# A change to a kernel

A Trainium2 kernel in Tile. Each change is traced through the code before it is run; then its result is given, and at the end why.

## The inputs

From the reference program:

~~~python
kernel_name = 'mk_decoder_preln_d2_seqx_r4_3fa9d4'
~~~

The reference program's inputs, by name, type and shape:

~~~text
x: float32 [32, 100, 256]
ctx_512: float32 [32, 361, 128]
L0_attn_Wq: float32 [16, 256, 64]
L0_attn_Wk: float32 [16, 256, 64]
L0_attn_Wv: float32 [16, 256, 64]
L0_attn_Wo: float32 [16, 64, 256]
L0_attn_bq: float32 [16, 64]
L0_attn_bk: float32 [16, 64]
L0_attn_bv: float32 [16, 64]
L0_attn_bo: float32 [256]
L0_xattn_Wq: float32 [256, 256]
L0_xattn_Wkv: float32 [512, 128]
L0_xattn_Wo: float32 [256, 256]
L0_ffn_gate_w: float32 [256, 8]
L0_ffn_Wg: float32 [8, 256, 704]
L0_ffn_Wu: float32 [8, 256, 704]
L0_ffn_Wd: float32 [8, 704, 256]
L0_ffn_Sg: float32 [256, 352]
L0_ffn_Su: float32 [256, 352]
L0_ffn_Sd: float32 [352, 256]
L1_attn_W1: float32 [256, 768]
L1_attn_b1: float32 [768]
L1_attn_W2: float32 [256, 256]
L1_attn_b2: float32 [256]
L1_xattn_Wq: float32 [256, 1024]
L1_xattn_Wk: float32 [128, 1024]
L1_xattn_Wv: float32 [128, 1024]
L1_xattn_Wo: float32 [1024, 256]
L1_xattn_bo: float32 [256]
L1_ffn_gate_weight: float32 [64, 256]
L1_ffn_e_bias: float32 [64]
L1_ffn_w1: float32 [64, 128, 256]
L1_ffn_w2: float32 [64, 256, 128]
L1_ffn_w3: float32 [64, 128, 256]
L1_ffn_shared_gate: float32 [256, 256]
L1_ffn_shared_up: float32 [256, 256]
L1_ffn_shared_down: float32 [256, 256]
~~~

## The kernel

This version passes the check below. Parts that the changes do not touch are left out, as marked.

~~~python
from contextlib import ExitStack
import concourse.bass as bass
import concourse.tile as tile
from concourse import mybir
from concourse._compat import with_exitstack
from concourse.masks import make_identity
F32 = mybir.dt.float32
I32 = mybir.dt.int32
U32 = mybir.dt.uint32
AF = mybir.ActivationFunctionType
ALU = mybir.AluOpType
AX = mybir.AxisListType
P = 128
NB = 32
T = 100
NT = NB * T
D = 256
NK = D // P
H = 16
L = 361
KC = 121
NKC = 3
LP = KC * NKC
CD = 128
E0, I0, IS0 = 8, 704, 352
E1, F1, FS1 = 64, 128, 256
TOPK, NG, TG, CAP = 8, 8, 4, 256
SCALE1 = 2.5
EPS = 1e-5
LOW = -3.0e38
class Kernel:
    def __init__(self, ctx, tc, a):
        self.ctx, self.tc, self.nc, self.a = ctx, tc, tc.nc, a
        nc = tc.nc
        self.n_evac = 0
        self.const = ctx.enter_context(tc.tile_pool(name="const", bufs=1))
        self.wts = ctx.enter_context(tc.tile_pool(name="wts", bufs=1))
        self.ps = ctx.enter_context(
            tc.tile_pool(name="ps", bufs=1, space=bass.MemoryType.PSUM)
        )
        self.x = self.const.tile([T, NB, D], F32, tag="x", name="x_sb")
        xd = a["x"].rearrange("b t d -> t b d")
        for g in range(8):
            nc.sync.dma_start(self.x[:, 4 * g : 4 * g + 4, :], xd[:, 4 * g : 4 * g + 4, :])
        self.xnT = self.const.tile([P, NK, NT], F32, tag="xnT", name="xnT")
        self.ident = self.const.tile([P, P], F32, tag="ident", name="ident")
        make_identity(nc, self.ident)
    def bank(self, tag, bufs):
        return self.ps.tile([P, 512], F32, tag=tag, name=f"ps_{tag}", bufs=bufs)
    def bank_s(self):
        return self.bank("s", 3)
    def bank_t(self):
        return self.bank("t", 2)
    def bank_m(self):
        return self.bank("m", 2)
    def bank_z(self):
        return self.bank("z", 1)
    def evac(self, out, in_, act_of=2):
        self.n_evac += 1
        if act_of and self.n_evac % act_of == 0:
            self.nc.scalar.copy(out, in_)
        else:
            self.nc.vector.tensor_copy(out, in_)
    def mm(self, out, pairs):
        n = len(pairs)
        for i, (l, r) in enumerate(pairs):
            self.nc.tensor.matmul(out, lhsT=l, rhs=r, start=(i == 0), stop=(i == n - 1))
    def row_bias(self, pool, src, n, tag):
        t = pool.tile([P, n], F32, tag=tag, name=tag)
        self.nc.sync.dma_start(t, src.partition_broadcast(P))
        return t
    def mid(self, ap, n):
        p, f = ap.shape
        return ap.unsqueeze(1).to_broadcast([p, n, f])
    def last(self, ap, n):
        shape = list(ap.shape) + [n]
        return ap.unsqueeze(len(shape) - 1).to_broadcast(shape)
    def tri(self, pool, name, pattern, mult, on, off, base=0):
        t = pool.tile([T, T], F32, tag=name, name=name)
        self.nc.gpsimd.memset(t, on)
        self.nc.gpsimd.affine_select(
            out=t, in_=t, compare_op=ALU.is_ge, fill=off, base=base,
            pattern=[[pattern, T]], channel_multiplier=mult,
        )
        return t
    def layernorm(self, ph, bias=None, keep=None):
        nc, x = self.nc, self.x
        with self.tc.tile_pool(name=f"ln{ph}", bufs=1) as lp:
            st = lp.tile([T, NB, 6], F32, tag="st", name="st")
            mv = lp.tile([T, NB, 2], F32, tag="mv", name="mv")
            rstd = lp.tile([T, NB], F32, tag="rstd", name="rstd")
            G = 8
            for g in range(0, NB, G):
                gs = slice(g, g + G)
                for b in range(g, g + G):
                    nc.vector.bn_stats(st[:, b, :], x[:, b, :])
                    nc.vector.bn_aggr(mv[:, b, :], st[:, b, :])
                nc.vector.tensor_scalar_add(rstd[:, gs], mv[:, gs, 1], EPS)
                nc.scalar.activation(rstd[:, gs], rstd[:, gs], AF.Sqrt)
                nc.vector.reciprocal(rstd[:, gs], rstd[:, gs])
                for b in range(g, g + G, 2):
                    xn = lp.tile([T, 2, D], F32, tag="xn", name="xn", bufs=3)
                    for j in range(2):
                        nc.vector.tensor_scalar(
                            xn[:, j, :], x[:, b + j, :], mv[:, b + j, 0:1], rstd[:, b + j : b + j + 1],
                            ALU.subtract, ALU.mult,
                        )
                        if bias is not None:
                            nc.gpsimd.tensor_tensor(
                                x[:, b + j, :], x[:, b + j, :], bias[:T, :], ALU.add
                            )
                    if keep is not None:
                        nc.sync.dma_start(
                            keep[b * T : (b + 2) * T, :].rearrange("(j t) d -> t j d", t=T), xn
                        )
                    pt = self.bank_t()[:, : NK * 2 * T].rearrange("p (k c) -> p k c", k=NK)
                    for k in range(NK):
                        for j in range(2):
                            nc.tensor.transpose(
                                pt[:, k, j * T : (j + 1) * T],
                                xn[:, j, k * P : (k + 1) * P], self.ident[:T, :T],
                            )
                    self.evac(self.xnT[:, :, b * T : (b + 2) * T], pt)
    def xn_of(self, k, b, n=1):
        return self.xnT[:, k, b * T : (b + n) * T]
    def scaled(self, pool, zT, pz, rz):
        nc = self.nc
        n = rz.shape[2]
        pt = self.bank_t()[:, : 4 * T].rearrange("p (c t) -> p c t", c=4)
        by_row = pool.tile([T, 4, n, P // n], F32, tag="by_row", name="by_row", bufs=2)
        nc.gpsimd.tensor_copy(by_row, self.last(rz, P // n))
        for c in range(4):
            nc.tensor.transpose(
                pt[:, c, :], by_row[:, c].rearrange("p h d -> p (h d)"), self.ident[:T, :T]
            )
        rT = pool.tile([P, 4, T], F32, tag="rT", name="rT", bufs=2)
        nc.scalar.copy(rT, pt)
        nc.vector.tensor_tensor(zT, pz, rT, ALU.mult)
    def out_proj(self, b, zT, wo):
        nc = self.nc
        po = self.bank_m()[:T, :D]
        self.mm(po, [(zT[:, c, :], wo[:, c, :]) for c in range(zT.shape[1])])
        nc.vector.tensor_tensor(self.x[:, b, :], po, self.x[:, b, :], ALU.add)
    def l0_attn(self):
        nc, tc, a = self.nc, self.tc, self.a
        with ExitStack() as st:
            wp = self.wts
            w = wp.tile([P, 8192], F32, tag="wA", name="wA0")
            wq, wk, wv, wo = (w[:, i * 2048 : (i + 1) * 2048] for i in range(4))
            wq, wk, wv = (v.rearrange("p (k n) -> p k n", k=NK) for v in (wq, wk, wv))
            wo = wo.rearrange("p (c n) -> p c n", c=8)
            for t, n in ((wq, "wq0"), (wk, "wk0"), (wv, "wv0"), (wo, "wo0")):
                nc.sync.dma_start(t, a[n].rearrange("(k p) n -> p k n", p=P))
            cp = st.enter_context(tc.tile_pool(name="c0a", bufs=1))
            pool = st.enter_context(tc.tile_pool(name="p0a", bufs=2))
            bqk = cp.tile([P, 2, 8], F32, tag="bqk", name="bqk")
            nc.sync.dma_start(bqk[:, 0, :], a["bq0"])
            nc.sync.dma_start(bqk[:, 1, :], a["bk0"])
            bv = self.row_bias(cp, a["bv0"], 1024, "bv")
            bo = self.row_bias(cp, a["bo0"], D, "bo")
            keep = self.tri(cp, "keep", -1, 1, 1.0, 0.0)
            neg = self.tri(cp, "neg", -1, 1, 0.0, -100000.0)
            self.layernorm("0a", bias=bo)
            for b0 in range(0, NB, 2):
                qkT = []
                for s, ws in enumerate((wq, wk)):
                    t = pool.tile([P, 8, 2 * T], F32, tag=f"qk{s}", name=f"qk{s}")
                    for c in range(0, 8, 2):
                        pm = self.bank_m()[:, : 4 * T].rearrange("p (c t) -> p c t", c=2)
                        for j in range(2):
                            self.mm(pm[:, j, :], [
                                (ws[:, k, (c + j) * P : (c + j + 1) * P], self.xn_of(k, b0, 2))
                                for k in range(NK)
                            ])
                        for j in range(2):
                            if j:
                                nc.scalar.activation(
                                    t[:, c + j, :], pm[:, j, :], AF.Identity, bias=bqk[:, s, c + j : c + j + 1]
                                )
                            else:
# ... lines 181 to 186 left out
    def l0_attn_batch(self, pool, b, at, qT, kT, wv, bv, wo, keep, neg):
        nc = self.nc
        cols = slice(at, at + T)
        v = pool.tile([T, 1024], F32, tag="v", name="v")
# ... lines 191 to 196 left out
        zT = pool.tile([P, 8, T], F32, tag="zT", name="zT")
        for g in range(2):
            s = pool.tile([T, 2, 4, T], F32, tag="s", name="s", bufs=3)
# ... lines 200 to 209 left out
            m = pool.tile([T, 8], F32, tag="m", name="m", bufs=3)
# ... lines 211 to 213 left out
            rz = pool.tile([T, 8], F32, tag="rz", name="rz", bufs=3)
# ... lines 215 to 217 left out
            for j in range(2):
# ... lines 219 to 221 left out
                sT = pool.tile([T, 4, T], F32, tag="sT", name="sT", bufs=3)
# ... lines 223 to 231 left out
    def xattn_probs(self, b):
        self.pe = [b.tile([T, LP], F32, tag=f"pe{i}", name=f"pe{i}") for i in range(4)]
        for t in self.pe:
            self.nc.gpsimd.memset(t[:, L:], 0.0)
        self.n_pe = 0
    def padded_values(self, pool, n, p, chunks):
        vs = [pool.tile([p, chunks, H * 32], F32, tag=f"v{i}", name=f"v{i}") for i in range(n)]
        for v in vs:
            self.nc.gpsimd.memset(v, 0.0)
        return vs
    def unpadded(self, v):
        return v.rearrange("p (h d) -> p h d", h=H)[:, :, :16]
    def xattn_batch(self, pool, q_of, k_of, v, rows, zT):
        nc = self.nc
        per = P // rows
        sums = pool.tile([T, H], F32, tag="sums", name="sums")
        e, eT, pz = {}, {}, {}
        def scores(h):
            ps = self.bank_s()[:T, :L]
            self.mm(ps, [(q_of(h), k_of(h))])
            m = pool.tile([T, 1], F32, tag="m", name="m", bufs=4)
            nc.vector.tensor_reduce(m, ps, AX.X, ALU.max, negate=True)
            e[h] = self.pe[self.n_pe % len(self.pe)]
            self.n_pe += 1
            nc.scalar.activation(e[h][:, :L], ps, AF.Exp, bias=m, accum_out=sums[:, h : h + 1])
        def turn(h):
            pt = self.bank_t()[:KC, : NKC * T].rearrange("p (c t) -> p c t", c=NKC)
            for c in range(NKC):
                nc.tensor.transpose(pt[:, c, :], e[h][:, c * KC : (c + 1) * KC], self.ident[:T, :T])
            eT[h] = pool.tile([KC, NKC, T], F32, tag="eT", name="eT", bufs=4)
            self.evac(eT[h], pt, 3)
        def values(h):
# ... lines 264 to 272 left out
            rz = pool.tile([T, 4, per], F32, tag="rz", name="rz")
# ... lines 274 to 281 left out
    def l0_xattn(self):
        nc, tc, a = self.nc, self.tc, self.a
        with ExitStack() as st:
            w = self.wts.tile([P, 3584], F32, tag="wB", name="wB0")
# ... lines 286 to 292 left out
            cp = st.enter_context(tc.tile_pool(name="c0x", bufs=1))
            self.xattn_probs(cp)
            vs = self.padded_values(cp, 3, KC, NKC)
            pool = st.enter_context(tc.tile_pool(name="p0x", bufs=2))
            self.layernorm("0x")
            for b0 in range(0, NB, 4):
                qT = pool.tile([P, 4, 4 * T], F32, tag="qT", name="qT")
# ... lines 300 to 303 left out
                for b in range(b0, b0 + 4):
                    cT = pool.tile([CD, LP], F32, tag="cT", name="cT", bufs=3)
                    nc.sync.dma_start(cT, a["ctxT"][:, b, :])
                    kT = pool.tile([P, 4, L], F32, tag="kT", name="kT")
# ... lines 308 to 318 left out
                    zT = pool.tile([P, 4, T], F32, tag="zT", name="zT")
# ... lines 320 to 326 left out
    def l1_xattn(self):
        nc, tc, a = self.nc, self.tc, self.a
        with ExitStack() as st:
            w = self.wts.tile([P, 8192], F32, tag="wA", name="wA1")
# ... lines 331 to 337 left out
            cp = st.enter_context(tc.tile_pool(name="c1x", bufs=1))
            self.xattn_probs(cp)
            bo = self.row_bias(cp, a["xbo1"], D, "bo")
            pool = st.enter_context(tc.tile_pool(name="p1x", bufs=2))
            self.layernorm("1x", bias=bo)
            for b0 in range(0, NB, 2):
                qT = pool.tile([P, 8, 2 * T], F32, tag="qT", name="qT")
# ... lines 345 to 352 left out
                for b in (b0, b0 + 1):
                    cT = pool.tile([CD, LP], F32, tag="cT", name="cT", bufs=3)
                    nc.sync.dma_start(cT, a["ctxT"][:, b, :])
                    kT = pool.tile([P, 8, L], F32, tag="kT", name="kT")
# ... lines 357 to 360 left out
                    v = pool.tile([KC, NKC, 1024], F32, tag="v", name="v")
# ... lines 362 to 368 left out
                    zT = pool.tile([P, 8, T], F32, tag="zT", name="zT")
                    self.xattn_batch(
                        pool,
                        lambda h: qT[rows[h % 2], h // 2, at],
                        lambda h: kT[rows[h % 2], h // 2, :],
                        v, 64, zT,
                    )
                    self.out_proj(b, zT, wo)
    def l1_attn(self):
        nc, tc, a = self.nc, self.tc, self.a
        with ExitStack() as st:
            w = self.wts.tile([P, 3584], F32, tag="wB", name="wB1")
            wk = w[:, :1024].rearrange("p (k n) -> p k n", k=NK)
            wq = w[:, 1024:2048].rearrange("p (k n) -> p k n", k=NK)
            wv = w[:, 2048:2560].rearrange("p (k n) -> p k n", k=NK)
            wo = w[:, 2560:3584].rearrange("p (c n) -> p c n", c=4)
            for t, n in ((wk, "wk1"), (wq, "wq1"), (wv, "wv1"), (wo, "wo1")):
                nc.sync.dma_start(t, a[n].rearrange("(k p) n -> p k n", p=P))
            cp = st.enter_context(tc.tile_pool(name="c1a", bufs=1))
            pool = st.enter_context(tc.tile_pool(name="p1a", bufs=2))
            bqk = cp.tile([P, 2, 4], F32, tag="bqk", name="bqk")
            nc.sync.dma_start(bqk[:, 0, :], a["bq1"])
            nc.sync.dma_start(bqk[:, 1, :], a["bk1"])
            bv = self.row_bias(cp, a["bv1"], D, "bv")
            bo = self.row_bias(cp, a["bo1"], D, "bo")
            keep = self.tri(cp, "keepT", 1, -1, 1.0, 0.0)
            vs = self.padded_values(cp, 3, T, 1)
            self.layernorm("1a", bias=bo)
            for b0 in range(0, NB, 4):
                qkT = []
                for s, ws in enumerate((wq, wk)):
                    t = pool.tile([P, 4, 4 * T], F32, tag=f"qk{s}", name=f"qk{s}")
                    for c in range(4):
                        pm = self.bank_m()[:, : 4 * T]
                        self.mm(pm, [(ws[:, k, c * P : (c + 1) * P], self.xn_of(k, b0, 4)) for k in range(NK)])
                        nc.scalar.activation(t[:, c, :], pm, AF.Identity, bias=bqk[:, s, c : c + 1])
                    qkT.append(t)
                qT, kT = qkT
                for b in range(b0, b0 + 4):
                    at = slice((b - b0) * T, (b - b0 + 1) * T)
                    v = vs[b % 3][:, 0, :]
                    pm = self.bank_m()[:T, :D]
                    self.mm(pm, [(self.xn_of(k, b), wv[:, k, :]) for k in range(NK)])
                    nc.vector.tensor_tensor(
                        self.unpadded(v), *(t.rearrange("p (h d) -> p h d", h=H) for t in (pm, bv[:T, :])), ALU.add
                    )
                    pz = self.bank_z()[:, : 4 * T].rearrange("p (c t) -> p c t", c=4)
                    for j in range(4):
                        r = slice(32 * j, 32 * j + 32)
                        pq = self.bank_s()[:T, : 4 * T].rearrange("p (c t) -> p c t", c=4)
                        for c in range(4):
                            self.mm(pq[:, c, :], [(kT[r, c, at], qT[r, c, at])])
                        s = pool.tile([T, 4, T], F32, tag="s", name="s", bufs=4)
                        nc.vector.tensor_tensor(s, pq, self.mid(keep, 4), ALU.mult)
                        for c in range(4):
                            h = 4 * c + j
                            self.mm(pz[r, c, :], [(v[:, h * 32 : (h + 1) * 32], s[:, c, :])])
                    zT = pool.tile([P, 4, T], F32, tag="zT", name="zT")
                    nc.scalar.copy(zT, pz)
                    self.out_proj(b, zT, wo)
    def glu(self, pool, b0, wg, wu, wd, chunks, add):
        nc = self.nc
        n = len(chunks)
        hT = pool.tile([P, n, 4 * T], F32, tag="hT", name="hT")
        for i, (c0, c) in enumerate(chunks):
            pg, pu = self.bank_s()[:c, : 4 * T], self.bank_t()[:c, : 4 * T]
            for p, ws in ((pg, wg), (pu, wu)):
                self.mm(p, [(ws[:, k, c0 : c0 + c], self.xn_of(k, b0, 4)) for k in range(NK)])
            g = pool.tile([P, 4 * T], F32, tag="g", name="g", bufs=3)
            nc.scalar.activation(g[:c, :], pg, AF.Silu)
            nc.vector.tensor_tensor(hT[:c, i, :], pu, g[:c, :], ALU.mult)
        for b in range(b0, b0 + 4):
            pd = self.bank_m()[:T, :D]
            at = slice((b - b0) * T, (b - b0 + 1) * T)
            self.mm(pd, [(hT[:c, i, at], wd[:c, i, :]) for i, (_, c) in enumerate(chunks)])
            add(b, pd)
    def l0_ffn(self):
        nc, tc, a = self.nc, self.tc, self.a
        x = self.x
        chunks = [(c, min(P, I0 - c)) for c in range(0, I0, P)]
        schunks = [(c, min(P, IS0 - c)) for c in range(0, IS0, P)]
        n = len(chunks)
        with ExitStack() as st:
            cp = st.enter_context(tc.tile_pool(name="c0f", bufs=1))
            wp = st.enter_context(tc.tile_pool(name="w0f", bufs=2))
            pool = st.enter_context(tc.tile_pool(name="p0f", bufs=2))
            gw = cp.tile([P, NK, E0], F32, tag="gw", name="gw")
            nc.sync.dma_start(gw, a["gate0"].rearrange("(k p) n -> p k n", p=P))
            def load(g, u, d, width):
                wg = wp.tile([P, NK, I0], F32, tag="wg", name="wg")[:, :, :width]
                wu = wp.tile([P, NK, I0], F32, tag="wu", name="wu")[:, :, :width]
                wd = wp.tile([P, n, D], F32, tag="wd", name="wd")
                nc.sync.dma_start(wg, g.rearrange("(k p) i -> p k i", p=P))
                nc.sync.dma_start(wu, u.rearrange("(k p) i -> p k i", p=P))
                full = width // P
                nc.sync.dma_start(
                    wd[:, :full, :], d[: full * P, :].rearrange("(c p) n -> p c n", p=P)
                )
                nc.sync.dma_start(wd[: width - full * P, full, :], d[full * P :, :])
                return wg, wu, wd
            shared = load(a["sg0"], a["su0"], a["sd0"], IS0)
            self.layernorm("0f")
            pr = self.bank_z()[:T, : NB * E0].rearrange("p (b e) -> p b e", b=NB)
            for b in range(NB):
                self.mm(pr[:, b, :], [(self.xn_of(k, b), gw[:, k, :]) for k in range(NK)])
            lg = cp.tile([T, NB, E0], F32, tag="lg", name="lg")
            nc.vector.tensor_copy(lg, pr)
            top = cp.tile([T, NB, 8], F32, tag="top", name="top")
            ti = cp.tile([T, NB, 8], U32, tag="ti", name="ti")
            for b in range(NB):
                nc.vector.max(top[:, b, :], lg[:, b, :])
                nc.vector.max_index(ti[:, b, :], top[:, b, :], lg[:, b, :])
            tf = cp.tile([T, NB, 2], F32, tag="tf", name="tf")
            nc.vector.tensor_copy(tf, ti[:, :, 0:2])
            pr2 = cp.tile([T, 2, NB], F32, tag="pr2", name="pr2")
            nc.vector.tensor_tensor(pr2[:, 1, :], top[:, :, 1], top[:, :, 0], ALU.subtract)
            nc.scalar.activation(pr2[:, 1, :], pr2[:, 1, :], AF.Exp)
            nc.vector.tensor_scalar_add(pr2[:, 0, :], pr2[:, 1, :], 1.0)
            nc.vector.reciprocal(pr2[:, 0, :], pr2[:, 0, :])
            nc.vector.tensor_tensor(pr2[:, 1, :], pr2[:, 1, :], pr2[:, 0, :], ALU.mult)
            io = cp.tile([T, E0], F32, tag="io", name="io")
            nc.gpsimd.iota(io, pattern=[[1, E0]], base=0, channel_multiplier=0,
                           allow_small_or_imprecise_dtypes=True)
            comb = cp.tile([T, NB, E0], F32, tag="comb", name="comb")
            hot = cp.tile([T, NB, E0], F32, tag="hot", name="hot")
            for i, t in enumerate((comb, hot)):
                nc.vector.tensor_tensor(t, self.mid(io, NB), self.last(tf[:, :, i], E0), ALU.is_equal)
                nc.vector.tensor_tensor(t, t, self.last(pr2[:, i, :], E0), ALU.mult)
            nc.vector.tensor_tensor(comb, comb, hot, ALU.add)
            def plain(b, pd):
                nc.vector.tensor_tensor(x[:, b, :], pd, x[:, b, :], ALU.add)
            for b0 in range(0, NB, 4):
                self.glu(pool, b0, *shared, schunks, plain)
            for e in range(E0):
                w = load(a["wg0"][e], a["wu0"][e], a["wd0"][e], I0)
                def weighted(b, pd):
                    nc.vector.scalar_tensor_tensor(
                        x[:, b, :], pd, comb[:, b, e : e + 1], x[:, b, :], ALU.mult, ALU.add
                    )
                for b0 in range(0, NB, 4):
                    self.glu(pool, b0, *w, chunks, weighted)
    def l1_ffn(self):
        nc, tc, a = self.nc, self.tc, self.a
        x = self.x
        with ExitStack() as st:
            dram = st.enter_context(tc.tile_pool(name="dram", bufs=1, space=bass.MemoryType.DRAM))
            xn_d = dram.tile([NT, D], F32, tag="xn_d", name="xn_d")
            ye_d = dram.tile([E1 * CAP, D], F32, tag="ye_d", name="ye_d")
            w = self.wts.tile([P, 3584], F32, tag="wB", name="wB2")
            wg, wu, wd, gw = (
                w[:, o : o + m].rearrange("p (k n) -> p k n", k=NK)
                for o, m in ((0, 512), (512, 512), (1024, 512), (1536, 128))
            )
            for t, n in ((gw, "gate1"), (wg, "sg1"), (wu, "su1"), (wd, "sd1")):
                nc.sync.dma_start(t, a[n].rearrange("(k p) n -> p k n", p=P))
            cp = st.enter_context(tc.tile_pool(name="c1f", bufs=1))
            eb = self.row_bias(cp, a["e_bias1"], E1, "eb")
            self.layernorm("1f", keep=xn_d)
            slots = cp.tile([T, NB, TOPK], F32, tag="slots", name="slots")
            slot = cp.tile([T, NB, TOPK], I32, tag="slot", name="slot")
            wk = cp.tile([T, NB, TOPK], F32, tag="wk", name="wk")
            ids = cp.tile([P, 2, E1], I32, tag="ids", name="ids")
            def plain(b, pd):
                nc.vector.tensor_tensor(x[:, b, :], pd, x[:, b, :], ALU.add)
            with ExitStack() as rt:
                pool = rt.enter_context(tc.tile_pool(name="s1f", bufs=2))
                rp = rt.enter_context(tc.tile_pool(name="r1f", bufs=1))
                sc = self.scores(rp, gw)
                for b0 in range(0, NB, 4):
                    self.glu(pool, b0, wg, wu, wd, [(0, P), (P, P)], plain)
                self.route(rt, rp, sc, eb, slots, slot, wk, ids)
            pool = st.enter_context(tc.tile_pool(name="p1f", bufs=2))
            for e in range(E1):
                if e % 4 == 0:
                    we4 = pool.tile([P, 4, 768], F32, tag="we", name="we", bufs=3)
                    nc.sync.dma_start(we4, a["wexp"][e : e + 4].rearrange("e p n -> p e n"))
                we = we4[:, e % 4, :]
                xe = pool.tile([P, NK, CAP], F32, tag="xe", name="xe", bufs=3)
                pt = self.bank_t().rearrange("p (k s) -> p k s", k=NK)
                for s in range(2):
                    xg = pool.tile([P, D], F32, tag="xg", name="xg", bufs=8)
                    nc.gpsimd.indirect_dma_start(
                        out=xg, out_offset=None, in_=xn_d[:, :],
                        in_offset=bass.IndirectOffsetOnAxis(ap=ids[:, s, e : e + 1], axis=0),
                        bounds_check=NT - 1, oob_is_err=True,
                    )
                    for k in range(NK):
                        nc.tensor.transpose(
                            pt[:, k, s * P : (s + 1) * P], xg[:, k * P : (k + 1) * P], self.ident
                        )
                self.evac(xe, pt)
                ph = self.bank_s()
                for i in range(2):
                    self.mm(
                        ph[:, i * CAP : (i + 1) * CAP],
                        [(we[:, (2 * i + k) * P : (2 * i + k + 1) * P], xe[:, k, :]) for k in range(NK)],
                    )
                g = pool.tile([P, CAP], F32, tag="ge", name="ge", bufs=3)
                nc.scalar.activation(g, ph[:, :CAP], AF.Silu)
                hT = pool.tile([P, CAP], F32, tag="he", name="he", bufs=3)
                nc.vector.tensor_tensor(hT, ph[:, CAP:], g, ALU.mult)
                py = self.bank_m()
                for s in range(2):
                    self.mm(py[:, s * D : (s + 1) * D], [(hT[:, s * P : (s + 1) * P], we[:, 512:])])
                y = pool.tile([P, 2, D], F32, tag="ye", name="ye", bufs=3)
                self.evac(y, py.rearrange("p (s d) -> p s d", s=2))
                nc.sync.dma_start(
                    ye_d[e * CAP : (e + 1) * CAP, :].rearrange("(s p) d -> p s d", p=P), y
                )
            out = a["out"].rearrange("b t d -> t b d")
            for b in range(NB):
                for k in range(TOPK):
                    y = pool.tile([T, D], F32, tag="yk", name="yk", bufs=16)
                    nc.gpsimd.indirect_dma_start(
                        out=y, out_offset=None, in_=ye_d[:, :],
                        in_offset=bass.IndirectOffsetOnAxis(ap=slot[:, b, k : k + 1], axis=0),
                        bounds_check=E1 * CAP - 1, oob_is_err=True,
                    )
# ... lines 587 to 591 left out
    def scores(self, rp, gw):
        sc = rp.tile([T, NB, E1], F32, tag="sc", name="sc")
        for b0 in range(0, NB, 8):
            pr = self.bank_m()[:T, :].rearrange("p (b e) -> p b e", b=8)
            for j in range(8):
                self.mm(pr[:, j, :], [(self.xn_of(k, b0 + j), gw[:, k, :]) for k in range(NK)])
            self.nc.scalar.activation(sc[:, b0 : b0 + 8, :], pr, AF.Sigmoid)
        return sc
    def route(self, rt, rp, sc, eb, slots, slot, wk, ids):
        nc, tc = self.nc, self.tc
        r2 = rt.enter_context(tc.tile_pool(name="q1f", bufs=2))
        def t3(name, *shape, dt=F32):
            return rp.tile([T, NB, *shape], dt, tag=name, name=name)
        sfc = t3("sfc", E1)
        nc.vector.tensor_tensor(sfc, sc, self.mid(eb[:T, :], NB), ALU.add)
        def grouped(t):
            return t.rearrange("p b (g e) -> p (b g) e", g=NG)
        eq = t3("eq", E1)
        m1, m2, cnt = (rp.tile([T, NB * NG], F32, tag=n, name=n) for n in ("m1", "m2", "cnt"))
# ... lines 611 to 620 left out
        top, ti, tf = t3("top", 8), t3("ti", 8, dt=U32), t3("tf", 8)
# ... lines 622 to 625 left out
        io = rp.tile([T, E1], F32, tag="io", name="io")
        nc.gpsimd.iota(io, pattern=[[1, E1]], base=0, channel_multiplier=0,
                       allow_small_or_imprecise_dtypes=True)
        gm = rp.tile([T, NB, NG], F32, tag="gm", name="gm")
        for b in range(NB):
            hot = r2.tile([T, NG, TG], F32, tag="hotg", name="hotg")
# ... lines 632 to 647 left out
        sel = tmp
        nc.vector.tensor_scalar(sel, eq, LOW, None, ALU.is_equal)
        before = self.tri(rp, "before", 1, -1, 1.0, 0.0, base=-1)
        ones = rp.tile([T, T], F32, tag="ones", name="ones")
        nc.gpsimd.memset(ones, 1.0)
        acc = rp.tile([T, 2, E1], F32, tag="acc", name="acc")
        nc.gpsimd.memset(acc[:, 0, :], 0.0)
        key = rp.tile([E1, NT], F32, tag="key", name="key")
        rev = rp.tile([E1, NT], F32, tag="rev", name="rev")
        nc.gpsimd.iota(rev, pattern=[[-1, NT]], base=NT, channel_multiplier=0,
                       allow_small_or_imprecise_dtypes=True)
        pos = rp.tile([T, NB, TOPK], F32, tag="pos", name="pos")
        for b in range(NB):
# ... lines 661 to 671 left out
            hot = r2.tile([T, TOPK, E1], F32, tag="hot", name="hot")
# ... lines 673 to 675 left out
            pick = r2.tile([T, TOPK, E1], F32, tag="pick", name="pick")
            nc.gpsimd.tensor_tensor(pick, hot, self.mid(sc[:, b, :], TOPK), ALU.mult)
            nc.vector.tensor_reduce(wk[:, b, :], pick, AX.X, ALU.add)
            pick = r2.tile([T, TOPK, E1], F32, tag="pickp", name="pickp")
            nc.vector.tensor_tensor(pick, hot, self.mid(pp, TOPK), ALU.mult)
            nc.vector.tensor_reduce(pos[:, b, :], pick, AX.X, ALU.add)
        first = rp.tile([E1, CAP], F32, tag="first", name="first")
# ... lines 683 to 690 left out
        pt = self.bank_t()[:, : 2 * E1].rearrange("p (s e) -> p s e", s=2)
# ... lines 692 to 694 left out
        tot = rp.tile([T, NB], F32, tag="tot", name="tot")
# ... lines 696 to 706 left out
@with_exitstack
def decoder_kernel(ctx: ExitStack, tc: tile.TileContext, a):
    k = Kernel(ctx, tc, a)
    k.l0_attn()
    k.l0_xattn()
    k.l0_ffn()
    k.l1_attn()
    k.l1_xattn()
    k.l1_ffn()
def _laid_out(i):
    import numpy as np
    def t(a, *axes):
        return np.ascontiguousarray(np.asarray(a).transpose(*axes))
    def heads32(a):
        a = np.asarray(a)
        out = np.zeros(a.shape[:-1] + (H, 32), a.dtype)
        out[..., :16] = a.reshape(a.shape[:-1] + (H, 16))
        return out.reshape(a.shape[:-1] + (H * 32,))
    def columns(a):
        return np.ascontiguousarray(np.asarray(a).reshape(-1, P).T)
    i = {k: np.asarray(v) for k, v in i.items()}
    ctx = np.zeros((CD, NB, LP), i["ctx_512"].dtype)
    ctx[:, :, :L] = i["ctx_512"].transpose(2, 0, 1)
    w1, b1 = i["L1_attn_W1"], i["L1_attn_b1"]
    def expert_t(n, k):
        w = i[n].reshape(E1, -1, k, P).transpose(0, 3, 2, 1)
        return w.reshape(E1, P, -1)
# ... lines 734 to 778 left out
def kernel(**inputs):
# ... lines 780 to 783 left out
    for name, v in _laid_out(inputs).items():
        arrays[f"in_{name}"] = v
        a[name] = nc.dram_tensor(
            f"in_{name}", v.shape, mybir.dt.from_np(v.dtype), kind="ExternalInput"
        ).ap()
    a["out"] = nc.dram_tensor("out_0", (NB, T, D), F32, kind="ExternalOutput").ap()
# ... lines 790 to 793 left out
~~~

## The check

Each version is built for the chip and then run in the instruction-level simulator with its race detector on. The run must end, and the outputs must be finite and agree with the reference within bounds. A version can fail by a data race, a semaphore race, a deadlock, NaN or inf, wrong values, a read of memory that it has not written, or a refusal by the build. The simulator fills memory that was never written with NaN and refuses most reads of bytes that still belong to an earlier tile. Tile gives a tile its slot at its first write; tiles of one tag take their slots in the order in which the code first writes them, while other ready work may be reordered; a deadlock over slots is found when the kernel is built. The race detector takes semaphore waits and drains, with what follows from them, as order. Queue order serves between TensorE's matmuls and transposes, except in the row-tile case below; on another engine it does not order a compute instruction's write after an earlier compute instruction's read, whatever the distance. It also counts as data races, when nothing orders them, two engines on one PSUM bank and 32-partition quadrant, reads included; two matmuls from different row tiles of one tiling mode into one bank and quadrant; and two Pool instructions in which different Q7 cores both read or both write the same 16 partitions, the cores being counted from each operand's start partition. A wait on an engine's compute instruction covers its earlier compute instructions. Most reads of SBUF or PSUM bytes last written under another tensor's name are refused, padding included.

## Change 1, to the kernel above

~~~diff
--- before.py
+++ after.py
@@ -26,6 +26,9 @@
 E1, F1, FS1 = 64, 128, 256
 TOPK, NG, TG, CAP = 8, 8, 4, 256
 SCALE1 = 2.5
+BLK, BLK_BITS = 256, 8
+NBLK = (2 * NT + E0 * (BLK - 1)) // BLK
+WROW = NK * 2 * I0 + 6 * D
 EPS = 1e-5
 LOW = -3.0e38
 class Kernel:
@@ -45,6 +48,7 @@
         self.xnT = self.const.tile([P, NK, NT], F32, tag="xnT", name="xnT")
         self.ident = self.const.tile([P, P], F32, tag="ident", name="ident")
         make_identity(nc, self.ident)
+        self.stage_weights()
     def bank(self, tag, bufs):
         return self.ps.tile([P, 512], F32, tag=tag, name=f"ps_{tag}", bufs=bufs)
     def bank_s(self):
@@ -83,7 +87,7 @@
             pattern=[[pattern, T]], channel_multiplier=mult,
         )
         return t
-    def layernorm(self, ph, bias=None, keep=None):
+    def layernorm(self, ph, bias=None, keep=None, rows=None):
         nc, x = self.nc, self.x
         with self.tc.tile_pool(name=f"ln{ph}", bufs=1) as lp:
             st = lp.tile([T, NB, 6], F32, tag="st", name="st")
@@ -99,7 +103,10 @@
                 nc.scalar.activation(rstd[:, gs], rstd[:, gs], AF.Sqrt)
                 nc.vector.reciprocal(rstd[:, gs], rstd[:, gs])
                 for b in range(g, g + G, 2):
-                    xn = lp.tile([T, 2, D], F32, tag="xn", name="xn", bufs=3)
+                    if rows is not None:
+                        xn = rows[:, b : b + 2, :]
+                    else:
+                        xn = lp.tile([T, 2, D], F32, tag="xn", name="xn", bufs=3)
                     for j in range(2):
                         nc.vector.tensor_scalar(
                             xn[:, j, :], x[:, b + j, :], mv[:, b + j, 0:1], rstd[:, b + j : b + j + 1],
@@ -442,71 +449,227 @@
             at = slice((b - b0) * T, (b - b0 + 1) * T)
             self.mm(pd, [(hT[:c, i, at], wd[:c, i, :]) for i, (_, c) in enumerate(chunks)])
             add(b, pd)
+    def stage_weights(self):
+        nc, a = self.nc, self.a
+        dram = self.ctx.enter_context(
+            self.tc.tile_pool(name="dram0", bufs=1, space=bass.MemoryType.DRAM)
+        )
+        self.w_d = dram.tile([E0 * P, WROW], F32, tag="w_d", name="w_d")
+        self.xe_d = dram.tile([NBLK * BLK, D], F32, tag="xe_d", name="xe_d")
+        self.y_d = dram.tile([NBLK * BLK, D], F32, tag="y_d", name="y_d")
+        for e in range(E0):
+            row = self.w_d[e * P : (e + 1) * P, :]
+            for k in range(NK):
+                for j, n in enumerate(("wg0", "wu0")):
+                    src = a[n][e][k * P : (k + 1) * P, :]
+                    o = k * 2 * I0
+                    nc.sync.dma_start(row[:, o + 640 * j : o + 640 * (j + 1)], src[:, :640])
+                    nc.sync.dma_start(
+                        row[:, o + 1280 + 64 * j : o + 1280 + 64 * (j + 1)], src[:, 640:]
+                    )
+            o = 2 * NK * I0
+            src = a["wd0"][e]
+            for c in range(5):
+                nc.sync.dma_start(row[:, o + c * D : o + (c + 1) * D], src[c * P : (c + 1) * P, :])
+            for j in range(2):
+                nc.sync.dma_start(row[64 * j : 64 * j + 64, o + 5 * D :], src[640:, :])
     def l0_ffn(self):
         nc, tc, a = self.nc, self.tc, self.a
         x = self.x
-        chunks = [(c, min(P, I0 - c)) for c in range(0, I0, P)]
         schunks = [(c, min(P, IS0 - c)) for c in range(0, IS0, P)]
-        n = len(chunks)
         with ExitStack() as st:
             cp = st.enter_context(tc.tile_pool(name="c0f", bufs=1))
-            wp = st.enter_context(tc.tile_pool(name="w0f", bufs=2))
             pool = st.enter_context(tc.tile_pool(name="p0f", bufs=2))
             gw = cp.tile([P, NK, E0], F32, tag="gw", name="gw")
             nc.sync.dma_start(gw, a["gate0"].rearrange("(k p) n -> p k n", p=P))
-            def load(g, u, d, width):
-                wg = wp.tile([P, NK, I0], F32, tag="wg", name="wg")[:, :, :width]
-                wu = wp.tile([P, NK, I0], F32, tag="wu", name="wu")[:, :, :width]
-                wd = wp.tile([P, n, D], F32, tag="wd", name="wd")
-                nc.sync.dma_start(wg, g.rearrange("(k p) i -> p k i", p=P))
-                nc.sync.dma_start(wu, u.rearrange("(k p) i -> p k i", p=P))
-                full = width // P
-                nc.sync.dma_start(
-                    wd[:, :full, :], d[: full * P, :].rearrange("(c p) n -> p c n", p=P)
+            w = self.wts.tile([P, 3584], F32, tag="wB", name="wBs")
+            sg = w[:, : NK * IS0].rearrange("p (k n) -> p k n", k=NK)
+            su = w[:, NK * IS0 : 2 * NK * IS0].rearrange("p (k n) -> p k n", k=NK)
+            sd = w[:, 2 * NK * IS0 : 2 * NK * IS0 + 3 * D].rearrange("p (c n) -> p c n", c=3)
+            nc.sync.dma_start(sg, a["sg0"].rearrange("(k p) i -> p k i", p=P))
+            nc.sync.dma_start(su, a["su0"].rearrange("(k p) i -> p k i", p=P))
+            nc.sync.dma_start(sd[:, :2, :], a["sd0"][:256, :].rearrange("(c p) n -> p c n", p=P))
+            nc.sync.dma_start(sd[: IS0 - 256, 2, :], a["sd0"][256:, :])
+            xn = self.wts.tile([P, 8192], F32, tag="wA", name="wAn")[:T, :].rearrange(
+                "t (b d) -> t b d", b=NB
+            )
+            self.layernorm("0f", rows=xn)
+            slot, pr2, wid = self.route0(cp, gw)
+            def scatter(b, k):
+                got = nc.gpsimd.indirect_dma_start(
+                    out=self.xe_d[:, :],
+                    out_offset=bass.IndirectOffsetOnAxis(ap=slot[:, b, k : k + 1], axis=0),
+                    in_=xn[:, b, :], in_offset=None,
+                    bounds_check=NBLK * BLK - 1, oob_is_err=True,
                 )
-                nc.sync.dma_start(wd[: width - full * P, full, :], d[full * P :, :])
-                return wg, wu, wd
-            shared = load(a["sg0"], a["su0"], a["sd0"], IS0)
-            self.layernorm("0f")
-            pr = self.bank_z()[:T, : NB * E0].rearrange("p (b e) -> p b e", b=NB)
-            for b in range(NB):
-                self.mm(pr[:, b, :], [(self.xn_of(k, b), gw[:, k, :]) for k in range(NK)])
-            lg = cp.tile([T, NB, E0], F32, tag="lg", name="lg")
-            nc.vector.tensor_copy(lg, pr)
-            top = cp.tile([T, NB, 8], F32, tag="top", name="top")
-            ti = cp.tile([T, NB, 8], U32, tag="ti", name="ti")
-            for b in range(NB):
-                nc.vector.max(top[:, b, :], lg[:, b, :])
-                nc.vector.max_index(ti[:, b, :], top[:, b, :], lg[:, b, :])
-            tf = cp.tile([T, NB, 2], F32, tag="tf", name="tf")
-            nc.vector.tensor_copy(tf, ti[:, :, 0:2])
-            pr2 = cp.tile([T, 2, NB], F32, tag="pr2", name="pr2")
-            nc.vector.tensor_tensor(pr2[:, 1, :], top[:, :, 1], top[:, :, 0], ALU.subtract)
-            nc.scalar.activation(pr2[:, 1, :], pr2[:, 1, :], AF.Exp)
-            nc.vector.tensor_scalar_add(pr2[:, 0, :], pr2[:, 1, :], 1.0)
-            nc.vector.reciprocal(pr2[:, 0, :], pr2[:, 0, :])
-            nc.vector.tensor_tensor(pr2[:, 1, :], pr2[:, 1, :], pr2[:, 0, :], ALU.mult)
-            io = cp.tile([T, E0], F32, tag="io", name="io")
-            nc.gpsimd.iota(io, pattern=[[1, E0]], base=0, channel_multiplier=0,
-                           allow_small_or_imprecise_dtypes=True)
-            comb = cp.tile([T, NB, E0], F32, tag="comb", name="comb")
-            hot = cp.tile([T, NB, E0], F32, tag="hot", name="hot")
-            for i, t in enumerate((comb, hot)):
-                nc.vector.tensor_tensor(t, self.mid(io, NB), self.last(tf[:, :, i], E0), ALU.is_equal)
-                nc.vector.tensor_tensor(t, t, self.last(pr2[:, i, :], E0), ALU.mult)
-            nc.vector.tensor_tensor(comb, comb, hot, ALU.add)
+                tc.declare_no_dep(got.ins, group="xe", reason="other rows")
+                tc.add_to_no_dep_group("xe", got.ins)
+                return got.ins
+            sent = [scatter(b, k) for b in range(NB) for k in range(2)]
             def plain(b, pd):
                 nc.vector.tensor_tensor(x[:, b, :], pd, x[:, b, :], ALU.add)
             for b0 in range(0, NB, 4):
-                self.glu(pool, b0, *shared, schunks, plain)
-            for e in range(E0):
-                w = load(a["wg0"][e], a["wu0"][e], a["wd0"][e], I0)
-                def weighted(b, pd):
+                self.glu(pool, b0, sg, su, sd, schunks, plain)
+            hs = [cp.tile([P, 6, BLK], F32, tag=f"h{i}", name=f"h{i}") for i in range(2)]
+            for h in hs:
+                nc.gpsimd.memset(h[64:, 5, :], 0.0)
+            for j in range(NBLK):
+                self.block0(pool, j, wid, hs[j % 2], sent)
+            for b in range(NB):
+                for k in range(2):
+                    y = pool.tile([T, D], F32, tag="yk", name="yk", bufs=8)
+                    nc.gpsimd.indirect_dma_start(
+                        out=y, out_offset=None, in_=self.y_d[:, :],
+                        in_offset=bass.IndirectOffsetOnAxis(ap=slot[:, b, k : k + 1], axis=0),
+                        bounds_check=NBLK * BLK - 1, oob_is_err=True,
+                    )
                     nc.vector.scalar_tensor_tensor(
-                        x[:, b, :], pd, comb[:, b, e : e + 1], x[:, b, :], ALU.mult, ALU.add
-                    )
-                for b0 in range(0, NB, 4):
-                    self.glu(pool, b0, *w, chunks, weighted)
+                        x[:, b, :], y, pr2[:, k, b : b + 1], x[:, b, :], ALU.mult, ALU.add
+                    )
+    def block0(self, pool, j, wid, h, sent):
+        nc, tc = self.nc, self.tc
+        w = pool.tile([P, WROW], F32, tag="w", name="w")
+        nc.gpsimd.indirect_dma_start(
+            out=w, out_offset=None, in_=self.w_d[:, :],
+            in_offset=bass.IndirectOffsetOnAxis(ap=wid[:, j : j + 1], axis=0),
+            bounds_check=E0 * P - 1, oob_is_err=True,
+        )
+        xe = pool.tile([P, 2, D], F32, tag="xe", name="xe")
+        got = nc.sync.dma_start(
+            xe, self.xe_d[j * BLK : (j + 1) * BLK, :].rearrange("(s p) d -> p s d", p=P)
+        )
+        for i in sent:
+            tc.add_manual_dep(
+                got.ins, i.name,
+                mybir.DependencyInfo(mybir.DependencyClass.Sync, mybir.DependencyReason.DATA),
+                reason="rows of the block",
+            )
+        pt = self.bank_t().rearrange("p (k s) -> p k s", k=NK)
+        for s in range(2):
+            for k in range(NK):
+                nc.tensor.transpose(
+                    pt[:, k, s * P : (s + 1) * P], xe[:, s, k * P : (k + 1) * P], self.ident
+                )
+        xT = pool.tile([P, NK, BLK], F32, tag="xT", name="xT")
+        self.evac(xT, pt)
+        for c in range(6):
+            ps = self.bank_s()
+            if c < 5:
+                for i in range(2):
+                    o = 640 * i + c * P
+                    self.mm(ps[:, i * BLK : (i + 1) * BLK], [
+                        (w[:, k * 2 * I0 + o : k * 2 * I0 + o + P], xT[:, k, :]) for k in range(NK)
+                    ])
+                g = pool.tile([P, BLK], F32, tag="g", name="g", bufs=3)
+                nc.scalar.activation(g, ps[:, :BLK], AF.Silu)
+                nc.vector.tensor_tensor(h[:, c, :], ps[:, BLK:], g, ALU.mult)
+            else:
+                self.mm(ps[:, :BLK], [
+                    (w[:, k * 2 * I0 + 1280 : (k + 1) * 2 * I0], xT[:, k, :]) for k in range(NK)
+                ])
+                u = pool.tile([64, BLK], F32, tag="u", name="u")
+                nc.vector.tensor_copy(u, ps[64:, :BLK])
+                g = pool.tile([P, BLK], F32, tag="g", name="g", bufs=3)
+                nc.scalar.activation(g[:64, :], ps[:64, :BLK], AF.Silu)
+                nc.vector.tensor_tensor(h[:64, 5, :], u, g[:64, :], ALU.mult)
+        py = self.bank_m()
+        o = 2 * NK * I0
+        for s in range(2):
+            self.mm(py[:, s * D : (s + 1) * D], [
+                (h[:, c, s * P : (s + 1) * P], w[:, o + c * D : o + (c + 1) * D]) for c in range(6)
+            ])
+        y = pool.tile([P, 2, D], F32, tag="y", name="y")
+        self.evac(y, py.rearrange("p (s d) -> p s d", s=2))
+        nc.sync.dma_start(
+            self.y_d[j * BLK : (j + 1) * BLK, :].rearrange("(s p) d -> p s d", p=P), y
+        )
+    def route0(self, cp, gw):
+        nc = self.nc
+        def t3(name, *shape, dt=F32):
+            return cp.tile([T, NB, *shape], dt, tag=name, name=name)
+        pr = self.bank_z()[:T, : NB * E0].rearrange("p (b e) -> p b e", b=NB)
+        for b in range(NB):
+            self.mm(pr[:, b, :], [(self.xn_of(k, b), gw[:, k, :]) for k in range(NK)])
+        lg = t3("lg", E0)
+        nc.vector.tensor_copy(lg, pr)
+        top, ti, tf = t3("top", 8), t3("ti", 8, dt=U32), t3("tf", 2)
+        for b in range(NB):
+            nc.vector.max(top[:, b, :], lg[:, b, :])
+            nc.vector.max_index(ti[:, b, :], top[:, b, :], lg[:, b, :])
+        nc.vector.tensor_copy(tf, ti[:, :, 0:2])
+        pr2 = cp.tile([T, 2, NB], F32, tag="pr2", name="pr2")
+        nc.vector.tensor_tensor(pr2[:, 1, :], top[:, :, 1], top[:, :, 0], ALU.subtract)
+        nc.scalar.activation(pr2[:, 1, :], pr2[:, 1, :], AF.Exp)
+        nc.vector.tensor_scalar_add(pr2[:, 0, :], pr2[:, 1, :], 1.0)
+        nc.vector.reciprocal(pr2[:, 0, :], pr2[:, 0, :])
+        nc.vector.tensor_tensor(pr2[:, 1, :], pr2[:, 1, :], pr2[:, 0, :], ALU.mult)
+        io = cp.tile([T, E0], F32, tag="io", name="io")
+        nc.gpsimd.iota(io, pattern=[[1, E0]], base=0, channel_multiplier=0,
+                       allow_small_or_imprecise_dtypes=True)
+        hot = [t3(f"hot{k}", E0) for k in range(2)]
+        for k in range(2):
+            nc.vector.tensor_tensor(
+                hot[k], self.mid(io, NB), self.last(tf[:, :, k], E0), ALU.is_equal
+            )
+        sel = t3("sel", E0)
+        nc.vector.tensor_tensor(sel, hot[0], hot[1], ALU.add)
+        before = self.tri(cp, "before", 1, -1, 1.0, 0.0, base=-1)
+        ones = cp.tile([T, P], F32, tag="ones", name="ones")
+        nc.gpsimd.memset(ones, 1.0)
+        flat = sel.rearrange("t b e -> t (b e)")
+        pp, pa = self.bank_m(), self.bank_t()
+        self.mm(pp[:T, : NB * E0], [(before, flat)])
+        self.mm(pa[:, : NB * E0], [(ones, flat)])
+        run = [cp.tile([P, NB, E0], F32, tag=f"run{i}", name=f"run{i}") for i in range(2)]
+        nc.vector.tensor_copy(run[0], pa[:, : NB * E0].rearrange("p (b e) -> p b e", b=NB))
+        i, n = 0, 1
+        while n < NB:
+            nc.vector.tensor_copy(run[1 - i][:, :n, :], run[i][:, :n, :])
+            nc.vector.tensor_tensor(run[1 - i][:, n:, :], run[i][:, n:, :], run[i][:, :-n, :], ALU.add)
+            i, n = 1 - i, 2 * n
+        run = run[i]
+        count = cp.tile([P, E0], I32, tag="count", name="count")
+        nc.vector.tensor_scalar(count, run[:, NB - 1, :], float(BLK - 1), None, ALU.add)
+        nc.vector.tensor_single_scalar(count, count, BLK_BITS, op=ALU.arith_shift_right)
+        ends = [cp.tile([P, E0], F32, tag=f"ends{i}", name=f"ends{i}") for i in range(2)]
+        blocks = cp.tile([P, E0], F32, tag="blocks", name="blocks")
+        nc.vector.tensor_copy(blocks, count)
+        nc.vector.tensor_copy(ends[0], blocks)
+        i, n = 0, 1
+        while n < E0:
+            nc.vector.tensor_copy(ends[1 - i][:, :n], ends[i][:, :n])
+            nc.vector.tensor_tensor(ends[1 - i][:, n:], ends[i][:, n:], ends[i][:, :-n], ALU.add)
+            i, n = 1 - i, 2 * n
+        ends = ends[i]
+        first = cp.tile([P, E0], F32, tag="first", name="first")
+        nc.vector.tensor_tensor(first, ends, blocks, ALU.subtract)
+        nc.vector.tensor_scalar_mul(first, first, float(BLK))
+        pos = t3("pos", E0)
+        nc.vector.tensor_tensor(
+            pos, pp[:T, : NB * E0].rearrange("p (b e) -> p b e", b=NB), self.mid(first[:T, :], NB), ALU.add
+        )
+        nc.vector.tensor_tensor(pos[:, 1:, :], pos[:, 1:, :], run[:T, :-1, :], ALU.add)
+        slot = t3("slot", 2, dt=I32)
+        slots = t3("slots", 2)
+        for k in range(2):
+            nc.vector.tensor_tensor(hot[k], hot[k], pos, ALU.mult)
+            nc.vector.tensor_reduce(slots[:, :, k], hot[k], AX.X, ALU.add)
+        nc.vector.tensor_copy(slot, slots)
+        jo = cp.tile([P, NBLK], F32, tag="jo", name="jo")
+        nc.gpsimd.iota(jo, pattern=[[1, NBLK]], base=0, channel_multiplier=0,
+                       allow_small_or_imprecise_dtypes=True)
+        past = cp.tile([P, NBLK, E0], F32, tag="past", name="past")
+        nc.vector.tensor_tensor(past, self.last(jo, E0), self.mid(ends, NBLK), ALU.is_ge)
+        widf = cp.tile([P, NBLK], F32, tag="widf", name="widf")
+        nc.vector.tensor_reduce(widf, past, AX.X, ALU.add)
+        nc.vector.tensor_scalar(widf, widf, float(E0 - 1), float(P), ALU.min, ALU.mult)
+        row = cp.tile([P, 1], F32, tag="row", name="row")
+        nc.gpsimd.iota(row, pattern=[[0, 1]], base=0, channel_multiplier=1,
+                       allow_small_or_imprecise_dtypes=True)
+        nc.vector.tensor_scalar(widf, widf, row[:, 0:1], None, ALU.add)
+        wid = cp.tile([P, NBLK], I32, tag="wid", name="wid")
+        nc.vector.tensor_copy(wid, widf)
+        return slot, pr2, wid
     def l1_ffn(self):
         nc, tc, a = self.nc, self.tc, self.a
         x = self.x
~~~

### Trace

1. Hunks in order.
- Constants: `BLK`=256, `NBLK`=(6400+2040)//256=32, `WROW`=2·2·704+6·256=4352.
- `__init__` calls `stage_weights`.
- `layernorm` gains `rows`; `xn` becomes `rows[:, b:b+2, :]`.
- `stage_weights`: DRAM tiles `w_d` [1024,4352], `xe_d` and `y_d` [8192,256]; 15 DMAs per expert into `w_d`.
- `l0_ffn`: pool `w0f` removed; shared weights in tag `wB`, `xn` in tag `wA`; 64 scatters into `xe_d`; tiles `h0`, `h1`; 32 `block0` calls; 64 gathers from `y_d`.
- `block0`: tags `w`, `xe`, `xT`, `g`, `u`, `y`; banks t, s, m; manual dependencies on `sent`.
- `route0`: banks z, m, t; produces `slot`, `pr2`, `wid`.

2. Is all of `w_d` written? For k=0: gate 0..640, up 640..1280, gate tail 1280..1344, up tail 1344..1408. k=1 repeats from 1408 to 2816. Down chunks c=0..4 fill 2816..4096. Columns 4096..4352 get `src[640:, :]` (64 rows) on rows 0..63 and again on 64..127. The gather of a whole row into `w` meets only written bytes. These DMAs carry no `declare_no_dep`, so Tile orders the gather after them.

3. Tags in `wts` (bufs=1). `wB` is written in the order wB0, wBs, wB1, wB2; `wA` in the order wA0, wAn, wA1. wBs uses 704+704+768=2176 of 3584 columns. `glu` reads `sd[:96, 2, :]`, which `sd[: IS0 - 256, 2, :]` writes. wAn is written on partitions 0..99 by `tensor_scalar` and read only as `xn[:, j, ...]` and `xn[:, b, :]`. Its readers are the transposes and scatters, none of which needs wA1, so no slot cycle forms. The removed `load` took only its own `w0f` slot waits with it.

4. SBUF per partition. const and wts: 32768+25600+512+32768+14336=105984. p0f: w 34816, hT 9600, g 4800, xe, xT and y 4096 each, u 2048, yk 8192, total 71744. c0f is about 25200, of which `h0`, `h1` take 12288. ln0f is 1152. The sum is about 204000 bytes. The Trainium skill, "SBUF — State Buffer", gives about 208 KiB usable, 212992 bytes, which leaves roughly 8.7 KiB.

5. Slot arithmetic. `before` keeps 1.0 where column−partition−1≥0, so `pp[t]` counts earlier tokens of the same batch per expert. `pa` holds per-batch totals on all 128 partitions. Five doubling steps (n=1,2,4,8,16) make `run` inclusive over b; each step writes `[:n]` and `[n:]`, covering the tile. `count`=(total+255)>>8: the add gives an exact integer below 2^24 and the shift runs int32 to int32. With 800 tokens per expert, blocks=4, `ends`=4,8,…,32, `first`=0,1024,…,7168. The blocks sum to at most 8440/256, so at most 32 and every slot is below 8192. `pos`=pp+first+run[b−1] is unique per token and expert. `wid` for j=0 is 0·128+p; j=5 passes one end and gives 128+p; j=31 is capped at 7·128+p≤1023. Both `bounds_check` values hold.

6. PSUM in `route0`: `pp` (m) and `pa` (t) are separate banks, each written by one `mm` with start set, each read by VectorE only. `pp` is read before `glu` needs a second reuse of tag m, and that read does not depend on `glu`.

7. Scatter ordering. `declare_no_dep(..., group="xe")` removes edges among the 64 scatters, and step 5 shows they write distinct rows. Each `xe` load gets a Sync dependency on every member of `sent` through `tc.add_manual_dep`. The read of `xe_d` therefore follows all scatters.

8. Who writes every row that the load reads? The load is `self.xe_d[j * BLK : (j + 1) * BLK, :]` for j=0..31, all 8192 rows. The only writer is `scatter`: 32·2 DMAs of 100 rows, 6400 rows. `stage_weights` declares `xe_d` and writes nothing into it; no memset or zero DMA into it appears in the diff. So 8192−6400=1792 rows are never written, for any input. With 800 tokens for expert 0, blocks 0..2 are full and block 3 has rows 768..799 written and 800..1023 unwritten. Trailing blocks past `ends[7]` are wholly unwritten. No earlier tile owned these DRAM bytes, so they carry the simulator's NaN fill. The DMA reads NaN on every schedule.

9. Following the NaN. `nc.tensor.transpose(pt[...], xe[:, s, k*P:(k+1)*P], self.ident)` takes NaN partitions as input. The Trainium skill, "TensorE: Matmul & The Clock Gate", describes a transpose as the input transposed times identity. If computed that way, NaN times zero reaches all 128 columns of a partly filled half, real tokens included. If it is a pure move, NaN stays in the padding columns of `xT`, then `ps`, `g` through `Silu`, `h`, the padding partitions of `py`, and the padding rows of `y_d`. The final gather by `slot` selects only real rows. In both readings NaN would pass through TensorE, ScalarE and VectorE instructions; only the first would carry it into `x`. Whether the run stops at an intermediate NaN, the Trainium skill does not say.

10. Banks in `block0`. For c<5 two groups share one s bank: columns 0..255 finish both k matmuls before the start flag of columns 256..511 clears the bits, and the data stays. ScalarE reads the first half, and VectorE's read of the second half depends on `g`. For c=5 the weights are columns 1280..1408: gate on partitions 0..63, up on 64..127. VectorE reads quadrants 2–3, ScalarE quadrants 0–1. `u` and `g[:64, :]` both start at partition 0, so the `tensor_tensor` inputs agree. `py` runs s=0's six matmuls before s=1's.

11. `h`. `memset(h[64:, 5, :], 0.0)` covers what the loop never writes, and it meets the finite duplicate rows of step 2. Block j uses `hs[j % 2]`; the rewrite at j+2 waits on the reads at j by tracked dependency. The two memsets start at the same partition on different tiles.

12. Combine. `pr2[:, 0]`=1/(1+e^(d)) and `pr2[:, 1]`=e^(d)/(1+e^(d)) match k=0 and k=1. All 32 blocks of `y_d` are stored before the gathers, so those bytes are written. `yk` cycles eight slots, each freed by its VectorE reader. `_laid_out` lines 734–778 are left out; the slices agree with the shapes the old `load` used.

13. Weighing. Space, tags, indices, ordering and banks close. One fault is certain on every schedule: at least 1792 unwritten rows of `xe_d` are read by the loads, first at the earliest partly filled block. The fill is NaN, so the expected report is NaN on the way; a report as an unwritten read is the second possibility. A pass needs the NaN to stay in padding and go unreported. The forecast is failure by NaN.

Verdict before the run: it produces NaN or inf (chance of passing: 14 in 100).

### Result

The version produced NaN or inf.

~~~text
NonfiniteError: xe_d_82 has 44032 nan elements, 67.1875%
~~~

## Trying a fix

Step 8 found this fault: 44032 NaN elements are 172 rows of 256, 67.1875% of one 256-row block of `xe_d`, so 84 rows were scattered. This repair zeroes all of `xe_d` before any of the 64 scatters; the tiles `hs` can supply the zeros.

~~~diff
--- before.py
+++ after.py
@@ -496,4 +496,13 @@
             self.layernorm("0f", rows=xn)
             slot, pr2, wid = self.route0(cp, gw)
+            hs = [cp.tile([P, 6, BLK], F32, tag=f"h{i}", name=f"h{i}") for i in range(2)]
+            for h in hs:
+                nc.gpsimd.memset(h, 0.0)
+            zeroed = []
+            for r in range(0, NBLK * BLK, 4 * P):
+                z = nc.sync.dma_start(
+                    self.xe_d[r : r + 4 * P, :].rearrange("(s p) d -> p s d", p=P), hs[0][:, :4, :]
+                )
+                zeroed.append(z.ins)
             def scatter(b, k):
                 got = nc.gpsimd.indirect_dma_start(
@@ -503,4 +512,10 @@
                     bounds_check=NBLK * BLK - 1, oob_is_err=True,
                 )
+                for z in zeroed:
+                    tc.add_manual_dep(
+                        got.ins, z.name,
+                        mybir.DependencyInfo(mybir.DependencyClass.Sync, mybir.DependencyReason.DATA),
+                        reason="zeros before rows",
+                    )
                 tc.declare_no_dep(got.ins, group="xe", reason="other rows")
                 tc.add_to_no_dep_group("xe", got.ins)
@@ -511,7 +526,4 @@
             for b0 in range(0, NB, 4):
                 self.glu(pool, b0, sg, su, sd, schunks, plain)
-            hs = [cp.tile([P, 6, BLK], F32, tag=f"h{i}", name=f"h{i}") for i in range(2)]
-            for h in hs:
-                nc.gpsimd.memset(h[64:, 5, :], 0.0)
             for j in range(NBLK):
                 self.block0(pool, j, wid, hs[j % 2], sent)
~~~

Sixteen DMAs of 512 rows zero all 8192 rows, and each scatter waits for all sixteen, so padding rows stay finite through `block0`. The zeros come from `hs[0]`, so no SBUF is added; its first rewrite waits for those reads by a tracked dependency. The risks are the 1024 manual edges into the no-dependency group and a semaphore race or data race that the NaN hid. Neither looks likely from the code. Chance of passing: 77 in 100.

The patched version passed the check.

The run confirms, for the simulator, that `xe_d` is finite wherever it is read; the patched version was not run on a chip. The patch cures the fault. Which rows a scatter writes is known only at run time, so each one waits for all sixteen zero DMAs. No run tested the manual edges or the full memset of `hs[1]` alone.

## Why change 1 failed

NaN in the part of `xe_d` being accessed ends the run, even though the final gather by `slot` skips those rows; the rule comes from the message. It names no instruction; the stop is likely the `xe` load of a partly filled block. Before the change `l0_ffn` had no padding rows: `glu` read all tokens from `xnT`, which `layernorm` writes whole.

Harm on a chip is not settled. The matmuls keep padding in its own columns and partitions. The Trainium skill, "TensorE: Matmul & The Clock Gate", describes a transpose as input transposed times identity; whether a stale NaN in one row would reach other columns was not run.

The trace in hindsight. Step 8 decided it. The failing result settles step 9's doubt: the run stops on NaN in `xe_d` itself, likely at the load, so the path through the transposes, `ps` and `h` was not run with NaN. It also settles step 13's alternative: the report is NaN, not an unwritten read. Step 7 rested on the handling of `declare_no_dep` and `add_manual_dep`, and step 12 on the left-out part of `_laid_out`; the patched version keeps those lines and passes, which closes them for the simulator. The trace named no second fault, and none showed.

To carry over. When a change scatters rows by index into a DRAM buffer with block-padded slots and loads it back in whole blocks, compare rows scattered with rows loaded, and find the line that fills the difference before the first load.
